# A change to a kernel

A Trainium2 kernel in raw Bass. Each change is traced through the code before it is run; then its result is given, and at the end why.

## The inputs

The reference program's inputs, by name, type and shape:

~~~text
x: float32 [8, 512, 512]
ctx_768: float32 [8, 512, 384]
L0_xattn_Wv: float32 [256, 512]
L0_xattn_bv: float32 [256]
L0_xattn_Wt: float32 [256, 384]
L0_xattn_bt: float32 [256]
L0_ffn_w1: float32 [2048, 512]
L0_ffn_conv_w: float32 [2048, 1, 3]
L0_ffn_conv_b: float32 [2048]
L0_ffn_w2: float32 [512, 2048]
L1_xattn_w_q: float32 [512, 512]
L1_xattn_b_q: float32 [512]
L1_xattn_w_k: float32 [384, 512]
L1_xattn_b_k: float32 [512]
L1_xattn_w_v: float32 [384, 512]
L1_xattn_b_v: float32 [512]
L1_xattn_w_o: float32 [512, 512]
L1_xattn_b_o: float32 [512]
L1_ffn_W_r: float32 [512, 512]
L1_ffn_W_k: float32 [512, 512]
L1_ffn_W_v: float32 [512, 512]
L1_ffn_mu_r: float32 [512]
L1_ffn_mu_k: float32 [512]
~~~

## The kernel

This version passes the check below. Parts that the changes do not touch are left out, as marked.

~~~python
from contextlib import ExitStack
import numpy as np
import concourse.bass as bass
from concourse import mybir
F32 = mybir.dt.float32
F16 = mybir.dt.float16
BF16 = mybir.dt.bfloat16
ALU = mybir.AluOpType
ACT = mybir.ActivationFunctionType
AX = mybir.AxisListType
P = 128
B, S, D = 8, 512, 512
DC, H0, F = 384, 256, 2048
NH, DH = 16, 32
TT = S // P
KD, KC, KH, KF = D // P, DC // P, H0 // P, F // P
# ... lines 17 to 28 left out
    def wait(self, eng, b, k):
        n = self.count(b, k)
        if isinstance(n, int) and n <= 1 + self.base:
            return
        eng.wait_ge(self.sem, n)
        if not isinstance(n, int) and eng.engine in (mybir.EngineType.Pool, mybir.EngineType.DVE, mybir.EngineType.SP):
            eng.nop(nofuse=True)
def starts():
    each = lambda names, value: {n: value for n in names.split()}
# ... lines 38 to 50 left out
def program(nc, x_d, ctx_d, wv_d, bv_d, wt_d, bt_d, w1_d, cw_d, cb_d, w2_d,
            wq_d, bq_d, wk_d, bk_d, wvv_d, bvv_d, wo_d, bo_d, wr_d, wkk_d, wvo_d, mur_d, muk_d, out_d):
    with ExitStack() as ctx:
# ... lines 54 to 77 left out
        with ExitStack() as ffn:
# ... lines 79 to 81 left out
            env.update(w1q=raw[0][:, 0:KD * F // 2].bitcast(F16), cb=fm("cb", [P, KF]), cwm=fm("cwm", [P, 3 * KF]),
# ... lines 83 to 99 left out
def norm_tools(env, a, sem, tally, load=None, parts=False):
# ... lines 101 to 130 left out
    def chunk(e, b, c, bank, src=None):
        for q in range(TT):
            last = e.transpose(bank[:, q * P:(q + 1) * P], (src or z)[:, q, c * P:(c + 1) * P], env["ident"][:, :])
        last.then_inc(s_T.sem, 1)
    def tensor(e, b, T, free, ready=None, src=None):
        (ready or s_z).wait(e, b, TT)
        for c in range(KD):
            free.wait(e, b, max(c - 1, 0))
            chunk(e, b, c, T[c % 2], src)
    if parts:
        return stats, moments, normalise, pool, chunk, tensor, s_T, s_z, s_rstd
# ... lines 142 to 161 left out
def cosine_attention(env, x_d, ctx_d, wv_d, bv_d, wt_d, bt_d, raw, w1_d, w2_d, cw_d, cb_d):
    nc, X, tile, banks, ident, ones = (env[k] for k in ("nc", "X", "tile", "banks", "ident", "ones"))
    with ExitStack() as ctx:
# ... lines 165 to 179 left out
        cw = sb("cw", [P, 3 * KF])
# ... lines 181 to 192 left out
        s_zh, s_zl = tally("zh", KD), tally("zl", KD)
# ... lines 194 to 201 left out
        stats, moments, normalise, ln_p, chunk, ln_t, s_T, s_z, s_rstd = norm_tools(env, a, sem, tally, s_x, parts=True)
# ... lines 203 to 233 left out
        def _(e):
# ... lines 235 to 245 left out
            def split(b, i):
# ... lines 247 to 263 left out
            def step(b, last):
                split(b, 0)
                split(b, 1)
# ... lines 267 to 269 left out
                split(b, 2)
                split(b, 3)
# ... lines 272 to 278 left out
        def _(e):
            def high(b, c):
                s_proj.wait(e, b, 0)
                s_T.wait(e, b, c + 1)
                e.activation(zh[:, c, :], T[c][:, :], ACT.Copy).then_inc(s_zh.sem, 1)
# ... lines 284 to 321 left out
            for c in range(KD):
                high(0, c)
# ... lines 324 to 340 left out
            def step(b, last):
# ... lines 342 to 352 left out
                if not last:
# ... lines 354 to 357 left out
                    for c in range(KD):
                        high(b + 1, c)
# ... lines 360 to 364 left out
        def _(e):
            def low(b, c):
                s_zh.wait(e, b, c + 1)
                e.tensor_tensor(zl[:, c, :], T[c][:, :], zh[:, c, :], ALU.subtract).then_inc(s_zl.sem, 1)
# ... lines 369 to 404 left out
            def low_f(c):
                s_zh.wait(e, B, c + 1)
                e.tensor_tensor(zl[:, c, :], T[c][:, :], zh[:, c, :], ALU.subtract).then_inc(s_zl.sem, 1)
# ... lines 408 to 432 left out
            for c in range(KD):
                low(0, c)
            def step(b, last):
# ... lines 436 to 460 left out
                for c in range(KD):
                    if not last:
                        low(b + 1, c)
# ... lines 464 to 474 left out
        def _(e):
            e.wait_ge(s_const, 4)
            def project(b, i):
# ... lines 478 to 481 left out
                if i == KH:
                    s_zl.wait(e, b, KD)
# ... lines 484 to 527 left out
                    last = e.matmul(DB[q][:, :], pl[:, m, rows], ph[:, KH + m, :], start=False, stop=(m == KH - 1))
                last.then_inc(s_dot.sem, 1)
            def total(i):
                e.wait_ge(s_ws, sum(PARTS) + 2 if i else PARTS[0] + 1)
                s_root.wait(e, B - 1 if i else 2, 2)
                e.matmul(NV[:, 8 + i:9 + i], ones[:, :], totals[:, i:i + 1], start=True, stop=True).then_inc(s_wp, 1)
            def transposed(b, c, prev=None):
                if c == 0:
                    if b == B:
                        s_r2.wait(e, 0, TT)
                    else:
                        s_z.wait(e, b, TT)
                if prev is not None and c < 2:
                    s_zl.wait(e, prev, c + 1)
                if prev is not None and c >= 2:
                    s_y.wait(e, prev, c - 1)
                (f_chunk if b == B else chunk)(e, 0 if b == B else b, c, T[c])
            for c in range(KD):
                transposed(0, c)
            e.wait_ge(s_lo, 1)
            def step(b, last):
                for i in range(2 * KH):
                    project(b, i)
                    if b == 3 and i == 0:
                        total(0)
                norms_t(b)
                dots_high(b, 0)
                dots_high(b, 1)
                norms_v(b, (0, 1))
                norms_v(b, (2, 3))
                dots_high(b, 2)
                dots_high(b, 3)
                for q in range(TT):
                    dots_low(b, q)
                if last:
                    total(1)
                for c in range(KD):
                    transposed(b + 1, c, b)
            steps(e, step)
def ternary_ffn(env, raw, w2_d, ctx_d, wq_d, wk_d):
    nc, X, banks, ident, ones = (env[k] for k in ("nc", "X", "banks", "ident", "ones"))
    tile = lambda b, q: env["tile"](0 if isinstance(b, int) and b == B else b, q)
    with ExitStack() as ctx:
        sb = lambda n, shape, dt=F32: ctx.enter_context(nc.sbuf_tensor("f_" + n, shape, dt))
        sem = lambda n: env["sems"]["f"][n]
        tally = lambda n, per, by=1: Tally(sem(n), per, by)
        z, mv, rstd = (env["f"][k] for k in ("z", "mv", "rstd"))
        am, s1, rs1, s_am, s_r1, s_r2 = (env[k] for k in ("am", "s1", "rs1", "f_am", "f_r1", "f_r2"))
        w1q, cb, cwm, wm, wr, nround, round_c = (env[k] for k in ("w1q", "cb", "cwm", "wm", "wr", "nround", "round_c"))
        w2q = sb("w2q", [P, KF * D], F16)
        w1raw, w2raw = raw
        NG, NQ = 8, 8
        pairs = w1raw[:, KD * F // 2:].rearrange("p (j s i) -> p j s i", s=S, i=2)
        gq = w2raw[:, 0:NQ * S].rearrange("p (j s) -> p j s", s=S)
        whole16 = w2raw[:, 0:NQ * S].bitcast(F16).rearrange("p (j s t) -> p j s t", s=S, t=2)
        others = w2raw[:, NQ * S:].rearrange("p (j s i) -> p j s i", s=S, i=2)
        zz, wq, wkv, cf, ch = (env[k] for k in ("zz", "wq", "wkv", "cf", "ch"))
        zh = lambda odd, c: (zz, wq)[odd][:, c * S:(c + 1) * S]
        zl = lambda odd, c: (zz, wq)[odd][:, (KD + c) * S:(KD + c + 1) * S]
        raw_q = w1q[:, 0:2 * KD * D].bitcast(F32)
        raw_k = w1q[:, 2 * KD * D:2 * (KD + KC) * D].bitcast(F32)
        next_h = (wq[:, 0:KD * D], wkv[:, 0:KC * D])
        next_l = (wq[:, KD * D:2 * KD * D], wkv[:, KC * D:2 * KC * D])
        nmr = sb("nmr", [P, TT])
        am2, q2, s2, rs2 = sb("am2", [P, TT]), sb("q2", [P, TT]), sb("s2", [P, TT]), sb("rs2", [P, 2, TT])
        slot32 = lambda x, k: env[x][:, 2 * k * S:2 * (k + 1) * S].bitcast(F32)
# ... lines 594 to 601 stand in the diff
        GROUPS = ((0, NG), (NG, 14), (14, KF))
        SHIFT = 1536.0
        RAISE = ROUND + 0x6600
        y = [slot32("wkv", 4), slot32("wkv", 5), slot32("cx", 0), slot32("cx", 1)]
        t = env["cx"][:, 2 * KC * S:4 * KC * S].bitcast(F32).rearrange("p (n s) -> p n s", s=S)
        shift = sb("shift", [P, 1])
        ident16, nshift, w2sum = sb("ident16", [P, P], F16), sb("nshift", [P, P], F16), sb("w2sum", [P, D], F16)
        HB, AB, OB = banks[0:3], banks[3], banks[4:8]
        NHB = len(HB)
        s_wd, s_ws, s_wt, s_wq, s_c = (sem(n) for n in ("wd", "ws", "wt", "wq", "c"))
        s_zh, s_zl = tally("zh", KD), tally("zl", KD)
        s_h, s_y, s_c1, s_g = (tally(n, KF) for n in ("h", "y", "c1", "g"))
        s_t, s_c3, s_pk = tally("t", NSPLIT), tally("c3", NSPLIT), tally("pk", 2 * len(GROUPS) - 1)
        s_c2 = tally("c2", len(DIRECT))
        s_aT, s_am2, s_rs2, s_bc, s_s2b = (tally(n, k) for n, k in
                                                 (("aT", 1), ("am2", 3), ("rs2", 1), ("bc", 1), ("s2b", 1)))
        s_u, s_gq = tally("u", KF), tally("gq", KF - len(BY_ACT))
        s_nmr, s_ga = tally("nmr", 2), tally("ga", len(BY_ACT))
        s_l2, s_res = tally("l2", KF + TT - 1), tally("res", TT)
        s_tm = sem("tm")
        stats, moments, normalise, ln_p, chunk, ln_t, s_T, s_z, s_rstd = env["f_norm"]
        def g(odd, j):
            return (others if odd and j < NG else pairs)[:, j // 2, :, j % 2]
        nsplit = lambda j: sum(i not in DIRECT for i in range(j))
        ndirect = lambda j: sum(i in DIRECT for i in range(j))
        on_act = lambda r: r in BY_ACT
# ... lines 628 to 634 stand in the diff
        def rounded(e, b, r):
            if on_act(r):
                s_ga.wait(e, b, nact(r + 1))
            else:
                s_gq.wait(e, b, r + 1 - nact(r + 1))
        def slot(e, b, r):
            if r < NQ:
                s_l2.wait(e, b - 1, r + NQ + 1 if r + NQ + 1 < KF else s_l2.per)
            else:
                s_l2.wait(e, b, r - NQ + 1)
        def steps(e, step, unrolled=False):
            step(0, 0, False, False, True, True)
            step(1, 1, True, False, True, True)
            if unrolled:
                for b in range(2, B - 2):
                    step(b, b % 2, True, True, True, True)
            else:
                with e.Fori(1, B // 2 - 1) as pair:
                    step(pair * 2, 0, True, True, True, True)
                    step(pair * 2 + 1, 1, True, True, True, True)
            step(B - 2, 0, True, True, True, True)
            step(B - 1, 1, True, True, False, False, True)
        block = ctx.enter_context(nc.Block())
        @block.sync
        def _(e):
            credit(e, env, "s")
            credit(e, env, "m")
            s_h.wait(e, B - 1, KF)
            for r, d in ((raw_q, wq_d), (raw_k, wk_d)):
                e.dma_start(r.rearrange("p (c n) -> p c n", n=D), d.rearrange("(c p) n -> p c n", p=P)).then_inc(s_wd, 16)
            e.wait_ge(s_wd, 32)
            s_g.wait(e, B - 1, KF)
            s_pk.wait(e, B - 1, s_pk.per)
            e.dma_start(cf, ctx_d[0:DC, :].rearrange("(c p) s -> p c s", p=P)).then_inc(s_wd, 16)
        @block.gpsimd
        def _(e):
            e.memset(shift[:, :], RAISE).then_inc(s_c, 1)
            e.memset(nshift[:, :], -SHIFT).then_inc(s_c, 1)
            def scaled(b, odd, r):
                if r == 0:
                    s_s2b.wait(e, b, 1)
                o = g(odd, ORDER[r])
                e.tensor_tensor(o, o, s2b[:, :], ALU.mult).then_inc(s_u.sem, 1)
            def tap(b, odd, j):
                s_t.wait(e, b, nsplit(j + 1))
                s_c1.wait(e, b, j + 1)
                o = y[j % NY][:, 0:S - 1]
                e.tensor_tensor(o, o, t[:, (nsplit(j) + odd) % NTP, 0:S - 1], ALU.add).then_inc(s_c3.sem, 1)
            def centre(b):
                s_rstd.wait(e, b, 1)
                e.tensor_tensor(nmr[:, :], mv[:, :, 0], rstd[:, :], ALU.mult).then_inc(s_nmr.sem, 1)
                s_nmr.wait(e, b, 1)
                e.tensor_scalar(nmr[:, :], nmr[:, :], -1.0, None, ALU.mult).then_inc(s_nmr.sem, 1)
            def step(b, odd, has_a, has_c, ahead, ahead2, extra=False):
                for j in range(KF):
                    if has_c:
                        for r in in_step(lambda r: SCALED[r] - KF, j):
                            scaled(b - 2, odd, r)
                    if has_a:
                        for r in in_step(lambda r: SCALED[r], j):
                            scaled(b - 1, 1 - odd, r)
                    if ahead2 and j == 9:
                        ln_p(e, b + 2)
                        centre(b + 2)
                    if j not in DIRECT:
                        tap(b, odd, j)
# ... lines 701 to 707 stand in the diff
            def high(b, odd, c, bank):
                s_h.wait(e, b - 1, 0)
                s_T.wait(e, b, c + 1)
                e.activation(zh(odd, c), bank[:, :], ACT.Copy).then_inc(s_zh.sem, 1)
            def middle(b, odd, j):
                s_g.wait(e, b, j - NY + 1)
                s_h.wait(e, b, j + 1)
                e.activation(y[j % NY], hb(odd, j), ACT.Identity, bias=cb[:, j:j + 1],
                             scale=cwm[:, 3 * j + 1:3 * j + 2]).then_inc(s_y.sem, 1)
            def late(b, odd, j):
                p = nsplit(j)
                s_c3.wait(e, b, p + 1 - NTP if odd or p >= NTP else min(p - 1, 0))
                e.activation(t[:, (p + odd) % NTP, 0:S - 1], hb(odd, j)[:, 1:S], ACT.Copy,
                             scale=cwm[:, 3 * j + 2:3 * j + 3]).then_inc(s_t.sem, 1)
            def silu(b, odd, j, reused):
                if j in DIRECT:
                    s_c1.wait(e, b, j + 1)
                else:
                    s_c3.wait(e, b, nsplit(j + 1))
                if reused:
                    if j < NG:
                        rounded(e, b - 2, NG + j)
                    else:
                        rounded(e, b - 1, j - NG)
                e.activation(g(odd, j), y[j % NY], ACT.Silu).then_inc(s_g.sem, 1)
            def whole(b, odd, r):
                slot(e, b, r)
                s_u.wait(e, b, r + 1)
                e.activation(gq[:, r % NQ, :], g(odd, ORDER[r]), ACT.Copy, bias=RAISE).then_inc(s_ga.sem, 1)
            def rescaled(b, q):
                s_am.wait(e, b, 3)
                e.activation(z[:, q, :], z[:, q, :], ACT.Copy, scale=s1[:, q:q + 1], bias=ROUND)\
                    .then_inc(s_r1.sem, 1)
            def normalised(b, q):
                s_nmr.wait(e, b, 2)
                s_T.wait(e, b, 0)
                e.activation(z[:, q, :], tile(b, q), ACT.Identity, bias=nmr[:, q:q + 1], scale=rstd[:, q:q + 1])\
                    .then_inc(s_z.sem, 1)
            def spread_out(b):
                s_u.wait(e, b, 0)
                s_bc.wait(e, b, 1)
                e.activation(s2b[:, :], AB[:, :], ACT.Copy).then_inc(s_s2b.sem, 1)
            def settled(i):
                e.wait_ge(s_wt, 2 * (i + 1))
                last = e.activation(w2q[:, i * F:(i + 1) * F], w2raw[:, i * F:(i + 1) * F], ACT.Copy, bias=-ROUND)
                if i == KD - 1:
                    last.then_inc(s_wq, 1)
            def step(b, odd, has_a, has_c, ahead, ahead2, extra=False):
                for j in range(KF):
                    mine = []
                    if has_c:
                        mine += [(b - 2, odd, r) for r in in_step(lambda r: act_step(r) - KF, j) if on_act(r)]
                    if has_a:
                        mine += [(b - 1, 1 - odd, r) for r in in_step(act_step, j) if on_act(r)]
                    middle(b, odd, j)
                    if j not in DIRECT:
                        late(b, odd, j)
                    for m in mine:
                        whole(*m)
                    if j >= 2:
                        silu(b, odd, j - 2, has_c if j - 2 < NG else has_a)
                    elif has_a:
                        silu(b - 1, 1 - odd, KF - 2 + j, has_c)
                    if has_a and j == 7:
                        spread_out(b - 1)
                    if not has_a and j < TT:
                        normalised(1, j)
                    if not has_a and j in (4, 6, 8, 10):
                        settled(j // 2 - 2)
                    if has_a and not has_c and j == 1:
                        e.wait_ge(s_ws, 1)
                        e.activation(w2sum[:, :], AB[:, :], ACT.Copy).then_inc(s_wq, 1)
                    if ahead2 and j >= 12:
                        normalised(b + 2, j - 12)
                    late_by = 0 if has_a else 2
                    if ahead and j - late_by in (4, 5):
# ... lines 784 to 797 stand in the diff
            for n, r in enumerate((raw_q, raw_k)):
                e.activation(next_h[n], r, ACT.Copy, scale=WS).then_inc(s_wq, 1)
            spread_out(B - 1)
            for r in range(KF):
                e.wait_ge(s_tm, r + 1)
                slot(e, B - 1, r)
                e.activation(gq[:, r % NQ, :], g(1, ORDER[r]), ACT.Copy, bias=RAISE).then_inc(s_ga.sem, 1)
            e.wait_ge(s_wd, 48)
            s_c3.wait(e, B - 1, NSPLIT)
            e.activation(ch, cf, ACT.Copy).then_inc(s_wq, 1)
        @block.vector
        def _(e):
            def ratio(i):
                piece = w2raw[:, i * F:(i + 1) * F]
                e.tensor_scalar(piece, piece, wr[:, 1:2], 1.0, ALU.mult, ALU.min).then_inc(s_wt, 1)
            def ternary(i):
                piece = w2raw[:, i * F:(i + 1) * F]
                e.wait_ge(s_wt, 2 * i + 1)
                e.tensor_scalar(piece, piece, -1.0, ROUND, ALU.max, ALU.add).then_inc(s_wt, 1)
            def token_scales(b):
                s_z.wait(e, b, TT)
                e.tensor_reduce(am[:, :], z[:, :, :], AX.X, ALU.max, apply_absolute_value=True).then_inc(s_am.sem, 1)
                s_am.wait(e, b, 1)
                e.tensor_scalar(rs1[:, :], am[:, :], 1e-5, 1.0 / 127.0, ALU.max, ALU.mult).then_inc(s_am.sem, 1)
                s_am.wait(e, b, 2)
                e.reciprocal(s1[:, :], rs1[:, :]).then_inc(s_am.sem, 1)
            def rescale(b, q):
                s_r1.wait(e, b, q + 1)
                e.tensor_scalar(z[:, q, :], z[:, q, :], ROUND, rs1[:, q:q + 1], ALU.subtract, ALU.mult)\
                    .then_inc(s_r2.sem, 1)
            def low(b, odd, c, bank):
                s_zh.wait(e, b, c + 1)
                e.tensor_tensor(zl(odd, c), bank[:, :], zh(odd, c), ALU.subtract).then_inc(s_zl.sem, 1)
            def whole(b, odd, r):
                slot(e, b, r)
                s_u.wait(e, b, r + 1)
                e.tensor_scalar(gq[:, r % NQ, :], g(odd, ORDER[r]), RAISE, None, ALU.add).then_inc(s_gq.sem, 1)
            def taps(b, odd, j):
                s_y.wait(e, b, j + 1)
                h, o = hb(odd, j), y[j % NY]
                if j in DIRECT:
                    e.scalar_tensor_tensor(o[:, 0:S - 1], h[:, 1:S], cwm[:, 3 * j + 2:3 * j + 3], o[:, 0:S - 1],
                                           ALU.mult, ALU.add).then_inc(s_c2.sem, 1)
                    s_c2.wait(e, b, ndirect(j + 1))
                else:
                    s_t.wait(e, b, nsplit(j + 1))
                e.scalar_tensor_tensor(o[:, 1:S], h[:, 0:S - 1], cwm[:, 3 * j:3 * j + 1], o[:, 1:S],
                                       ALU.mult, ALU.add).then_inc(s_c1.sem, 1)
            def largest(b, odd, k):
                lo, hi = GROUPS[k]
                s_g.wait(e, b, hi)
                if k == 0:
                    s_aT.wait(e, b, 0)
                    s_pk.wait(e, b, 0)
                elif k > 1:
                    s_pk.wait(e, b, 2 * k - 1)
                src = others if odd and k == 0 else pairs
                e.tensor_reduce(part[:, :] if k else top[:, :], src[:, lo // 2:hi // 2, :, :].rearrange("p j s i -> p s j i"),
                                AX.XY, ALU.max, apply_absolute_value=True).then_inc(s_pk.sem, 1)
                if k:
                    s_pk.wait(e, b, 2 * k)
                    e.tensor_tensor(top[:, :], top[:, :], part[:, :], ALU.max).then_inc(s_pk.sem, 1)
            def scales(b):
                s_aT.wait(e, b, 1)
                e.tensor_reduce(am2[:, :], AB[:, :].rearrange("p (q n) -> p q n", n=P), AX.X, ALU.max)\
                    .then_inc(s_am2.sem, 1)
                s_am2.wait(e, b, 1)
                e.tensor_scalar(q2[:, :], am2[:, :], 1e-5, 1.0 / 127.0, ALU.max, ALU.mult).then_inc(s_am2.sem, 1)
                s_am2.wait(e, b, 2)
                s_bc.wait(e, b, 0)
                e.reciprocal(s2[:, :], q2[:, :]).then_inc(s_am2.sem, 1)
            def residual(b, odd, q):
                s_rs2.wait(e, b, 1)
                s_l2.wait(e, b, KF + q)
                e.scalar_tensor_tensor(tile(b, q), OB[q][:, :], rs2[:, odd, q:q + 1], tile(b, q),
                                       ALU.mult, ALU.add).then_inc(s_res.sem, 1)
            def back(b, odd):
                s_am2.wait(e, b, 2)
                s_res.wait(e, b - 1, 0)
                e.tensor_scalar(rs2[:, odd, :], q2[:, :], wm[:, 1:2], None, ALU.mult)\
                    .then_inc(s_rs2.sem, 1)
            def step(b, odd, has_a, has_c, ahead, ahead2, extra=False):
                for j in range(KF):
                    taps(b, odd, j)
                    if has_c:
                        for r in in_step(lambda r: dve_step(r) - KF, j):
                            if not on_act(r):
                                whole(b - 2, odd, r)
                    if has_a:
                        for r in in_step(dve_step, j):
                            if not on_act(r):
                                whole(b - 1, 1 - odd, r)
                    if not has_a and j < 2 * KD:
                        (ternary if j % 2 else ratio)(j // 2)
                    if ahead and j == (0 if has_a else 3):
                        token_scales(b + 1)
                    if has_a and j == 1:
                        largest(b - 1, 1 - odd, 2)
                    if has_a and j == 3:
                        scales(b - 1)
                        back(b - 1, 1 - odd)
                    late_by = 0 if has_a else 2
                    if ahead and j - late_by in (4, 5):
                        rescale(b + 1, 2 * (j - late_by - 4))
# ... lines 902 to 913 stand in the diff
                        for q in in_step(lambda q: (4, 5, 6, 6)[q] if q < TT else -1, j):
                            stats(e, b + 2, q)
                        if j == 7:
                            moments(e, b + 2)
            for q in range(TT):
                stats(e, 1, q)
# ... lines 920 to 925 stand in the diff
            back(B - 1, 1)
            for q in range(TT):
                residual(B - 2, 0, q)
            e.wait_ge(s_s2b.sem, s_s2b.count(B - 1, 1))
            for r in range(KF):
                o = g(1, ORDER[r])
                e.tensor_tensor(o, o, s2b[:, :], ALU.mult).then_inc(s_tm, 1)
            s_T.wait(e, B, KD)
            for n, r in enumerate((raw_q, raw_k)):
                e.wait_ge(s_wq, 3 + n)
                e.scalar_tensor_tensor(next_l[n], r, WS, next_h[n], ALU.mult, ALU.subtract).then_inc(s_tm, 1)
            for q in range(TT):
                residual(B - 1, 1, q)
        @block.tensor
        def _(e):
            def linear1(b, odd, j):
                if j == 0:
                    s_zl.wait(e, b, KD)
                s_c1.wait(e, b, j + 1 - NHB if odd or j >= NHB else min(j - 1, 0))
                for c in range(KD):
                    cols = slice(c * F + j * P, c * F + (j + 1) * P)
                    e.matmul(hb(odd, j), w1q[:, cols], zh(odd, c), start=(c == 0), stop=False)
                    last = e.matmul(hb(odd, j), w1q[:, cols], zl(odd, c), start=False, stop=(c == KD - 1))
                last.then_inc(s_h.sem, 1)
            def maxima(b):
                s_pk.wait(e, b, s_pk.per)
                for q in range(TT):
                    last = e.transpose(AB[:, q * P:(q + 1) * P], top[:, q * P:(q + 1) * P], ident[:, :])
                last.then_inc(s_aT.sem, 1)
            def spread(b):
                s_am2.wait(e, b, 3)
                for q in range(TT):
                    last = e.matmul(AB[:, q * P:(q + 1) * P], s2[:, q:q + 1].to_broadcast([P, P]), ident[:, :],
                                    start=True, stop=True)
                last.then_inc(s_bc.sem, 1)
            def unshift():
                for q in range(TT):
                    e.matmul(OB[q][:, :], nshift[:, :], w2sum[:, :], start=True, stop=False)
            def products(r):
                for q in range(TT):
                    last = e.matmul(OB[q][:, :], whole16[:, r % NQ, q * P:(q + 1) * P, 0], w2q[:, ORDER[r] * D:(ORDER[r] + 1) * D],
# ... lines 967 to 999 stand in the diff
                        last.then_inc(s_ws, 1)
                    if has_a and j == 4:
                        if not has_c:
                            e.wait_ge(s_wq, 2)
                        maxima(b - 1)
# ... lines 1005 to 1014 stand in the diff
                linear2(B - 2, r)
            spread(B - 1)
            s_res.wait(e, B - 1, 0)
            unshift()
            for r in range(KF):
                e.wait_ge(s_ga.sem, s_ga.count(B - 1, r + 1))
                products(r)
def softmax_attention(env, ctx_d, bq_d, bk_d, wv_d, bv_d, wo_d, bo_d, wr_d, wkk_d, mur_d, muk_d):
    nc, X, tile, banks, pairs, ident, ones = (env[k] for k in ("nc", "X", "tile", "banks", "pairs", "ident", "ones"))
    UNITS = 4 * TT
    NSH = 12
    Q_AT = ((-1, -1, 1, 3), (-1, -1, 1, 3), (0, 1, 2, 3), (0, 1, 2, 3))
    K_AT = ((3, 5, 7), (5, 7, 7), (7, 7.5, 11), (3, 3.5, 5))
    V_AT = ({2: (7, 7.5, 9, 11), 3: (11.5, 11.5, 13, 15)}, {}, {}, {0: (7, 7, 9, 11), 1: (11, 11.5, 13, 15)})
    T_AT = (8, 11, 11.5, 14)
    O_AT = ({}, {3: ((0, 0),), 7.5: ((0, 1),), 9: ((0, 2),), 11: ((0, 3),), 12: ((1, 0),), 13: ((1, 1),), 15: ((1, 2),)},
            {-1: ((1, 3),), 3: ((2, 0),), 5: ((2, 1),), 7: ((2, 2),), 9: ((2, 3),), 11: ((3, 0),), 11.5: ((3, 1),), 13: ((3, 2),)},
            {-1: ((3, 3),)})
    RES_AT = ({}, {12: 0}, {0: 1, 9: 2}, {0: 3})
    STATS_AT, MOMENTS_AT, NORM_AT = {0: (0, 1, 2), 4: (3,)}, 4, (0, 1, 2, 3)
    DN_TILE, AN_AT = (1, 1, 1, 2), 12
    RC_AT = ({4: (0,), 8: (1,)}, {4: (0,), 10: (1,)}, {4: (0,), 10: (1,)}, {8: (0,), 12: (1,)})
    MIX_UNITS, XF_UNITS = (2, 4, 8, 10, 13), (3, 5, 9, 11)
    SLOT = (0, 4, 8, 4)
    END_BANK, END_UNITS = (6, 7, 2, 3), (8, 10, 12, 14)
    with ExitStack() as ctx:
        sb = lambda n, shape, dt=F32: ctx.enter_context(nc.sbuf_tensor("s_" + n, shape, dt))
        sem = lambda n: env["sems"]["s"][n]
        tally = lambda n, per, by=1: Tally(sem(n), per, by)
        z = sb("z", [P, TT, D])
        a = dict(st=sb("st", [P, TT, 6]), mv=sb("mv", [P, TT, 2]), ve=sb("ve", [P, TT]), rstd=sb("rstd", [P, TT]),
                 z=z)
        zz, cx, wq, wkv, mu, omu = (env[k] for k in ("zz", "cx", "wq", "wkv", "mu", "omu"))
        rows_of, zh, zl, cf, ch, cl = (env[k] for k in ("rows_of", "zh", "zl", "cf", "ch", "cl"))
        qkh = (rows_of(cx, 4 * KC, 4 * KC + 2), sb("qkh", [P, 2, S], F16))
        qkl = rows_of(cx, 4 * KC + 2, 4 * KC + 4)
        part_w = lambda x, k, i: x[:, i * k * D:(i + 1) * k * D]
        wh = dict(q=part_w(wq, KD, 0), k=part_w(wkv, KC, 0), v=part_w(wkv, KC, 2), o=sb("woh", [P, KD * D], F16)[:, :])
        wl = dict(q=part_w(wq, KD, 1), k=part_w(wkv, KC, 1), v=part_w(wkv, KC, 3), o=sb("wol", [P, KD * D], F16)[:, :])
        bq, bk, bv, bo = sb("bq", [P, NG]), sb("bk", [P, NG]), sb("bv", [P, NG]), sb("bo", [P, D])
        qkf = sb("qkf", [P, S])
        QA, KA = sb("QA", [P, NG, 4, S], F16), sb("KA", [P, NG, 4, S], F16)
        V = sb("V", [P, NG, TT, 4 * DH])
        mx, mrow = sb("mx", [P, 4, TT]), sb("mrow", [4 * TT, P], F16)
        E = sb("E", [P, 12, S])
        AT = sb("AT", [P, 2, S])
        ath, atl = sb("ath", [P, NG, S], F16), sb("atl", [P, NG, S], F16)
        zf = zz[:, :].bitcast(F32).rearrange("p (c s) -> p c s", s=S + 1)
        xh, xl = rows_of(cx, 0, 2 * KD), rows_of(cx, 2 * KD, 4 * KD)
        flat = lambda x: x.rearrange("p m h s -> p (m h s)").bitcast(F32)
        raw_k, raw_r = flat(QA[:, 0:2, :, :]), flat(QA[:, 2:4, :, :])
        part = [flat(KA[:, 0:1, :, :])[:, k * S:(k + 1) * S] for k in range(2)]
        xf = [flat(KA[:, 1:2, :, :])[:, k * S:(k + 1) * S] for k in range(2)] + [qkf[:, :]]
        HALF = KD * D // 2
        mixed_h = [(wq[:, 0:KD * D], wq[:, KD * D:]), (wkv[:, 0:KD * D], wkv[:, KD * D:2 * KD * D])]
        MX, MAXED, NUM, DEN, R6, R7 = banks[0:4], pairs[0:2], banks[4], banks[5], banks[6], banks[7]
        s_bank = lambda u, nxt: MX[u % (4 if nxt else 2)]
        q_bank = lambda m: 6 if m in (1, 2) else 7
        v_bank = lambda m: 7 if m == 1 else 6
        s_hi, s_lo, s_b, s_c = (sem(n) for n in ("hi", "lo", "b", "c"))
        s_raw = [sem(f"raw{i}") for i in range(4)]
        s_cf = tally("cf", 1, 16)
        s_zh, s_zl, s_ch, s_cl = tally("zh", KD), tally("zl", KD), tally("ch", KC), tally("cl", 1)
        s_p, s_qkf, s_qkh, s_qkl = (tally(n, 2 * NG) for n in ("p", "qkf", "qkh", "qkl"))
        s_vp, s_V = tally("vp", NG), tally("V", NG)
# ... lines 1080 to 1088 left out
        s_o, s_res, s_bo = tally("o", TT), tally("res", TT), tally("bo", TT)
# ... lines 1090 to 1092 left out
        stats, moments, normalise, ln_p, chunk, ln_t, s_T, s_z, s_rstd = norm_tools(norm_env, a, sem, tally, parts=True)
# ... lines 1094 to 1097 left out
        def group(b, m, ahead):
            return (b, m + ahead) if m + ahead < NG else (b + 1, m + ahead - NG)
# ... lines 1100 to 1115 left out
        def stack(e, b, m, w, which=range(12)):
# ... lines 1117 to 1121 left out
            high = qkh[m % 2]
            parts = ((high, high, qkl), (high, qkl, high))[w]
# ... lines 1124 to 1173 left out
        def _(e):
# ... lines 1175 to 1177 left out
            def low(b, m, w, f=qkf[:, :]):
                s_sh[(m - 1) % NG][w].wait(e, b, NSH if m else 0)
                s_qkh.wait(e, b, 2 * m + w + 1)
                e.tensor_tensor(qkl[:, w, :], f, qkh[m % 2][:, w, :], ALU.subtract).then_inc(s_qkl.sem, 1)
# ... lines 1182 to 1196 left out
            def step(b, m, first, last):
# ... lines 1198 to 1208 left out
                if proj:
                    low(*proj, 0)
# ... lines 1211 to 1215 left out
                if proj:
                    low(*proj, 1)
# ... lines 1218 to 1235 left out
            low(0, 0, 0)
            low(0, 0, 1, AT[:, 0, :])
# ... lines 1238 to 1240 left out
            low(0, 1, 0)
            low(0, 1, 1)
# ... lines 1243 to 1255 left out
        def _(e):
            def high(b, c, bank):
                s_p.wait(e, b, -1)
                s_T.wait(e, b, c + 1)
                e.activation(zh[:, c, :], bank[:, :], ACT.Copy).then_inc(s_zh.sem, 1)
# ... lines 1261 to 1326 left out
            def step(b, m, first, last):
# ... lines 1328 to 1347 left out
                elif div:
# ... lines 1349 to 1351 left out
                for u in range(UNITS):
# ... lines 1353 to 1357 left out
                    for c in range(KD):
                        if m == 1 and u <= T_AT[c] < u + 1:
                            if last:
                                shifted(c)
                            else:
                                high(b + 1, c, R7)
                    if last and m == 3 and u in MIX_UNITS:
                        mix(MIX_UNITS.index(u))
# ... lines 1366 to 1405 left out
        def _(e):
            def low(b, c, bank):
                s_zh.wait(e, b, c + 1)
                e.tensor_tensor(zl[:, c, :], bank[:, :], zh[:, c, :], ALU.subtract)\
                    .then_inc(s_zl.sem, 1)
# ... lines 1411 to 1422 left out
            def residual(b, q, bank=R6):
                s_bo.wait(e, b, q + 1)
                s_o.wait(e, b, q + 1)
                e.scalar_tensor_tensor(tile(b, q), bank[:, :], 1 / WS, tile(b, q), ALU.mult, ALU.add)\
                    .then_inc(s_res.sem, 1)
# ... lines 1428 to 1434 left out
            def step(b, m, first, last):
                proj, nxt, div, late = what(b, m, first, last)
                if last and m == 0:
                    s_res.wait(e, 1, 0)
                for u in range(UNITS):
                    if first and m == 0 and u == 5:
                        wvec(e, (1,))
                    if last and m == 3:
# ... lines 1443 to 1449 left out
                        if u in XF_UNITS:
                            mix(XF_UNITS.index(u))
                    if u in RES_AT[m] and not first:
                        residual(b - 1, RES_AT[m][u])
                    if nxt and u % 4 == 0:
                        maxima(*nxt, u // 4)
                    for c in range(KD):
                        if m == 1 and not last and u - 1 < T_AT[c] <= u:
                            low(b + 1, c, R7)
# ... lines 1459 to 1468 left out
                    if m == 1 and u in NORM_AT:
                        normalise(e, b + 1, (NORM_AT.index(u),))
# ... lines 1471 to 1479 left out
            high, low_r, raw_0 = mixed_h[1][0][:, :HALF], mixed_h[1][1][:, :HALF], raw_r[:, :HALF]
            e.tensor_scalar(high, raw_0, WS, None, ALU.mult).then_inc(s_lo, 1)
            e.wait_ge(s_lo, 5)
            e.scalar_tensor_tensor(low_r, raw_0, WS, high, ALU.mult, ALU.subtract).then_inc(s_lo, 1)
# ... lines 1484 to 1489 left out
            for q in range(TT):
                residual(B - 1, q, banks[END_BANK[q]])
# ... lines 1492 to 1495 left out
        def _(e):
# ... lines 1497 to 1504 left out
            def queries(b, m, w, c, bank=None):
                bank = bank or (7 if w else q_bank(m))
                n, k, xh, xl = (("q", KD, zh, zl), ("k", KC, ch, cl))[w]
                if c == 0:
                    if m == 0:
                        (s_zl, s_cl)[w].wait(e, b, (KD, 1)[w])
# ... lines 1511 to 1529 left out
            def maxima(b, m, q):
# ... lines 1531 to 1534 left out
                high = qkh[m % 2]
                for h in range(4):
                    head = slice(h * DH, (h + 1) * DH)
                    last = e.matmul(MX[h][:, :], high[head, 0, q * P:(q + 1) * P], high[head, 1, :], start=True, stop=True)
# ... lines 1539 to 1569 left out
            def transposed(b, c, end=False):
                if c == 0:
                    s_z.wait(e, b, TT)
                take(7)
                chunk(e, b, c, R7)
                reader[7] = (s_zh if end else s_zl, b, c + 1)
            def output(b, q, c, i=6, end=False):
                if end:
                    e.wait_ge(s_al.sem, s_al.count(b, c + 1) + (q if c == NG - 1 else 0))
                elif q == 0:
                    s_al.wait(e, b, c + 1)
                if c == 0:
# ... lines 1582 to 1586 left out
                    reader[i] = (s_res, b, q + 1)
# ... lines 1588 to 1592 left out
            def step(b, m, first, last):
# ... lines 1594 to 1596 left out
                def between(u):
                    if m == 1 and u in T_AT:
                        transposed(b + 1, T_AT.index(u), last)
# ... lines 1600 to 1613 left out
                    if last and m == NG - 1 and u in END_UNITS:
                        q = END_UNITS.index(u)
# ... lines 1616 to 1680 left out
            high, low = mixed_h[0]
            for c in range(KD):
                cols = slice(c * D, c * D + P)
                last = product(banks[0][:, :], lambda c: high[:, cols], lambda c: low[:, cols], lambda c: xh[:, c, :],
                               lambda c: xl[:, c, :], c, KD)
            last.then_inc(s_first_key, 1)
def channel_mix(env, wvo_d, out_d):
    nc, X, tile, banks, ident = (env[k] for k in ("nc", "X", "tile", "banks", "ident"))
    with ExitStack() as ctx:
# ... lines 1690 to 1729 left out
            def transposed(b):
                for q in range(TT):
                    cols = slice(q * P, (q + 1) * P)
                    s_zth.wait(e, b, q + 1)
                    e.dma_start_transpose(zTh[:, :, cols], zth[:, q, :]).then_inc(s_zT[q].sem, 16)
                    s_ztl.wait(e, b, q + 1)
                    e.dma_start_transpose(zTl[:, :, cols], ztl[:, q, :]).then_inc(s_zT[q].sem, 16)
# ... lines 1737 to 1782 left out
        def _(e):
            def high(b, q):
                s_z.wait(e, b, q + 1)
                e.activation(zth[:, q, :], z[:, q, :], ACT.Copy).then_inc(s_zth.sem, 1)
# ... lines 1787 to 1800 left out
            def keys(b, first=False):
                s_vp.wait(e, b, 0)
                for m in range(KD):
# ... lines 1804 to 1813 left out
                    if first and m < 2:
                        high(b + 1, 2 * m)
                        high(b + 1, 2 * m + 1)
# ... lines 1817 to 1820 left out
            def step(b, last, first=False):
                if not first and not last:
                    for q in range(TT):
                        high(b + 1, q)
# ... lines 1825 to 1838 left out
        def _(e):
# ... lines 1840 to 1849 left out
            def low(b, q):
                s_zth.wait(e, b, q + 1)
                e.tensor_tensor(ztl[:, q, :], z[:, q, :], zth[:, q, :], ALU.subtract).then_inc(s_ztl.sem, 1)
# ... lines 1853 to 1865 left out
            def step(b, nxt, after, first=False):
                if nxt:
                    for q in range(TT):
# ... lines 1869 to 1871 left out
                        low(b + 1, q)
# ... lines 1873 to 1937 left out
def kernel(**inputs):
# ... lines 1939 to 1945 left out
    laid = [
# ... lines 1947 to 1951 left out
        ("cw", g["L0_ffn_conv_w"].reshape(KF, P, 3).transpose(1, 0, 2).reshape(P, 3 * KF)),
# ... lines 1953 to 1971 left out
~~~

## The check

Each version is built for the chip and then run in the instruction-level simulator with its race detector on. The run must end, and the outputs must be finite and agree with the reference within bounds. A version can fail by a data race, a semaphore race, a deadlock, NaN or inf, wrong values, a read of memory that it has not written, or a refusal by the build. The simulator fills memory that was never written with NaN and refuses most reads of bytes that still belong to an earlier tile. The race detector takes semaphore waits and drains, with what follows from them, as order. Queue order serves between TensorE's matmuls and transposes, except in the row-tile case below; on another engine it does not order a compute instruction's write after an earlier compute instruction's read, whatever the distance. It also counts as data races, when nothing orders them, two engines on one PSUM bank and 32-partition quadrant, reads included; two matmuls from different row tiles of one tiling mode into one bank and quadrant; and two Pool instructions in which different Q7 cores both read or both write the same 16 partitions, the cores being counted from each operand's start partition. A wait on an engine's compute instruction covers its earlier compute instructions. Most reads of SBUF or PSUM bytes last written under another tensor's name are refused, padding included.

## Change 1, to the kernel above

~~~diff
--- before.py
+++ after.py
@@ -594,8 +594,9 @@
         part, top, s2b = slot32("cx", 2), slot32("cx", 6), slot32("cx", 7)
         NY, NTP = 4, 3
         ORDER = tuple(range(NG, KF)) + tuple(range(NG))
-        SCALED = (7, 8, 8, 9, 10, 10, 11, 12, 13, 14, 15, 15, 16, 17, 18, 19)
-        SECOND = (15, 16, 16, 17, 18, 18, 19, 20, 20, 21, 21, 22, 23, 23, 24, 25)
+        SCALED = (7, 8, 8, 9, 10, 10, 11, 12, 14, 15, 16, 17, 18, 19, 20, 21)
+        SECOND = (16, 17, 18, 19, 20, 21, 22, 22, 23, 24, 24, 25, 26, 27, 28, 29)
+        TURN_AT = (8, 10, 12, 14)
         DIRECT = (2, 3, 7, 9, 13, 14)
         NSPLIT = KF - len(DIRECT)
         BY_ACT = (0, 1, 2, 4, 5, 6, 7, 8, 10, 11, 12, 14)
@@ -628,7 +629,6 @@
         nact = lambda r: sum(i < r for i in BY_ACT)
         hb = lambda odd, j: HB[(j + odd) % NHB][:, :]
         first_bank = lambda c: banks[3 - c % 2]
-        zbank = lambda c: OB[c - 1] if c else AB
         in_step = lambda when, j: [r for r in range(KF) if when(r) == j]
         dve_step = lambda r: SCALED[r] + 1
         act_step = lambda r: SCALED[r] + 2
@@ -701,7 +701,7 @@
             ln_p(e, 1)
             centre(1)
             steps(e, step)
-            for r in (12, 13, 14, 15):
+            for r in range(10, KF):
                 scaled(B - 2, 0, r)
         @block.scalar
         def _(e):
@@ -784,14 +784,14 @@
                         rescaled(b + 1, 2 * (j - late_by - 4))
                         rescaled(b + 1, 2 * (j - late_by - 4) + 1)
                     if ahead or extra:
-                        for c in in_step(lambda c: (10, 11, 11, 12)[c] if c < KD else -1, j):
-                            high(b + 1, 1 - odd, c, zbank(c))
+                        if j in TURN_AT:
+                            high(b + 1, 1 - odd, TURN_AT.index(j), AB)
             e.wait_ge(s_c, 2)
             e.activation(ident16[:, :], ident[:, :], ACT.Copy).then_inc(s_c, 1)
             steps(e, step)
             silu(B - 1, 1, KF - 2, True)
             silu(B - 1, 1, KF - 1, True)
-            for r in (10, 11, 12, 14):
+            for r in (8, 10, 11, 12, 14):
                 whole(B - 2, 0, r)
             e.wait_ge(s_wd, 32)
             s_T.wait(e, B, KD)
@@ -902,12 +902,12 @@
                         rescale(b + 1, 2 * (j - late_by - 4) + 1)
                     if j in (10, 15):
                         largest(b, odd, (10, 15).index(j))
-                    if has_c and j in (8, 9):
-                        residual(b - 2, odd, 2 * (j - 8))
-                        residual(b - 2, odd, 2 * (j - 8) + 1)
                     if ahead or extra:
-                        for c in in_step(lambda c: (11, 11, 12, 12)[c] if c < KD else -1, j):
-                            low(b + 1, 1 - odd, c, zbank(c))
+                        if j in TURN_AT:
+                            low(b + 1, 1 - odd, TURN_AT.index(j), AB)
+                    if has_c and j == 14:
+                        for q in range(TT):
+                            residual(b - 2, odd, q)
                     if ahead2 and isinstance(b, int) and b == B - 2 and j == 0:
                         s_res.wait(e, 1, 0)
                     if ahead2:
@@ -920,6 +920,7 @@
             moments(e, 1)
             steps(e, step, unrolled=True)
             largest(B - 1, 1, 2)
+            whole(B - 2, 0, 9)
             whole(B - 2, 0, 13)
             whole(B - 2, 0, 15)
             scales(B - 1)
@@ -967,33 +968,28 @@
                                     start=False, stop=(r == KF - 1))
                     if r == KF - 1 or q == TT - 1:
                         last.then_inc(s_l2.sem, 1)
-            def linear2(b, r, split=False):
+            def linear2(b, r):
                 if r == 0:
                     s_res.wait(e, b, 0)
-                    if split:
-                        s_zl.wait(e, b + 2, KD)
                     unshift()
                 rounded(e, b, r)
                 products(r)
-            def transposed(b, c, has_c, extra):
+            def transposed(b, c, extra):
                 if c == 0:
                     (s_z if extra else s_r2).wait(e, b, TT)
                     s_s2b.wait(e, b - 1, 0)
-                elif has_c:
-                    s_res.wait(e, b - 3, c)
-                chunk(e, b, c, zbank(c))
+                else:
+                    s_zl.wait(e, b, c)
+                chunk(e, b, c, AB)
             def step(b, odd, has_a, has_c, ahead, ahead2, extra=False):
                 for j in range(KF):
                     linear1(b, odd, j)
                     if has_c:
                         for r in in_step(lambda r: SECOND[r] - KF, j):
                             linear2(b - 2, r)
-                    if has_a:
-                        for r in in_step(lambda r: SECOND[r], j):
-                            linear2(b - 1, r, ahead or extra)
                     if not has_a and j == 15:
                         e.wait_ge(s_wq, 1)
-                        s_zl.wait(e, b + 1, 1)
+                        s_zl.wait(e, b + 1, KD)
                         for i in range(KF):
                             last = e.matmul(AB[:, :], ident16[:, :], w2q[:, i * D:(i + 1) * D],
                                             start=(i == 0), stop=(i == KF - 1))
@@ -1005,10 +1001,10 @@
                     if has_a and j == 7:
                         spread(b - 1)
                     if ahead or extra:
-                        for c in in_step(lambda c: (10, 11, 12, 12)[c] if c < KD else -1, j):
-                            transposed(b + 1, c, has_c, extra)
+                        if j in TURN_AT:
+                            transposed(b + 1, TURN_AT.index(j), extra)
             steps(e, step)
-            for r in range(1, 13):
+            for r in range(13):
                 linear2(B - 2, r)
             maxima(B - 1)
             for r in range(13, KF):
~~~

### Trace

1. The diff, hunk by hunk.
- `SCALED`, `SECOND`: later trips for `scaled`, both `whole`s and `linear2`. New `TURN_AT = (8, 10, 12, 14)`.
- `zbank` goes, so the bank choice `OB[c-1]`/`AB` goes.
- Pool tail: `scaled(B - 2, 0, r)` for r 10..15.
- ACT: `high` at j in `TURN_AT`, always from `AB`; tail `whole` gains r = 8.
- DVE: `low` at `TURN_AT` from `AB`; the residuals of b-2 move from j = 8, 9 to j = 14; tail gains `whole(B - 2, 0, 9)`.
- PE: `linear2` loses `split` and its `s_zl` wait; `transposed` waits `s_zl.wait(e, b, c)` for c > 0 in place of `s_res`; `linear2(b - 1, ...)` goes; the w2sum step waits `s_zl` to KD; tail `linear2` starts at r = 0.

2. Do the new tables cover each r exactly once? `SCALED` below 16 holds r 0..9, run as b-1. The rest (16..21) run as b-2 at j 0..5, and the Pool tail supplies 10..15 for B-2. ACT uses `SCALED[r] + 2`: r = 8 falls on 16, so 8, 10, 11, 12, 14 slide to the next step or to the tail, which lists those five. DVE uses +1: r = 9, 13, 15 slide, and the tail lists them. `SECOND` runs from 16 to 29, so every `linear2` belongs to b-2, and `range(13)` followed by `range(13, KF)` covers B-2 at the end. Coverage is complete.

3. Is the gq ring still safe and free of a cycle? `slot` for r < 8 waits on product r+8 of the batch before. ACT `whole` r = 0 runs at j = 9, and product 8 at j = 7; r = 7 runs at j = 14, and product 15 at j = 13. For r >= 8, r = 9 on DVE at j = 0 needs product 1 at PE j = 1, whose `linear1` asks only for taps of the step before. r = 13 at DVE j = 4 needs product 5 at PE j = 5, where `linear1` wants `s_c1` 3, taps 0 to 2. r = 15 at DVE j = 6 needs product 7 at PE j = 6, which wants taps up to 3. No cycle appears in these.

4. Are OB and its residuals ordered? Products of b-2 end at PE j = 13, and `residual` at DVE j = 14 waits `s_l2.wait(e, b, KF + q)`. The next `linear2` r = 0 waits `s_res.wait(e, b, 0)` before `unshift`. Because transposes no longer write OB, the dropped `s_zl` wait in `linear2` has nothing left to protect there.

5. Is AB shared safely? In a step with `has_a`, `maxima(b - 1)` writes AB at j = 4, after `linear1` j = 0 has waited `s_zl.wait(e, b, KD)`, so the earlier `low` reads are over; each `low` waited on its `high`, so those reads are too. `spread` at j = 7 waits `s_am2` 3, which follows the AB reduction. The first transpose at j = 8 waits `s_s2b.wait(e, b - 1, 0)`, which covers `spread_out(b-1)`'s read. Between chunks, `s_zl.wait(e, b, c)` covers the reads of the preceding chunk. In step 0 the w2sum matmuls wait for all four `low`s. AB is ordered, with one chunk in flight at a time.

6. That serial chain has to be run against the other instructions on each queue. In step 0 (`has_a` false, `ahead` and `ahead2` true) at j = 8: PE waits `s_r2` 4 of batch 1; ACT `rescaled` and DVE `rescale` ran at j = 6, 7, so chunk(1, 0) goes. ACT `high(1, 1, 0, AB)` follows, and DVE `low` raises `s_zl` to 1 for batch 1. At j = 10: chunk 1 passes on `s_zl` 1, then `high` and `low` raise it to 2.

7. Step 0, j = 12. PE: chunk 2 needs `s_zl` 2, which holds, so `s_T` reaches 3 of batch 1. ACT's order inside the trip is `middle`, `late`, the wholes, `silu`, then `if ahead2 and j >= 12: normalised(b + 2, j - 12)`, and only afterwards `if j in TURN_AT: high(...)`. Can `normalised(2, 0)` proceed?

8. `normalised` carries `s_T.wait(e, b, 0)` with b = 2, which means every chunk of batch 1, because z is one buffer that the transposes read. The other waits, `high`'s `s_T.wait(e, b, c + 1)` and `s_T.wait(e, B, KD)`, show one increment per chunk and KD = 4 per batch. The body of `count` is left out, but these uses fix its meaning. So ACT needs chunk(1, 3) before its first `normalised`.

9. Chunk(1, 3) is issued by PE at j = 14 after `s_zl.wait(e, 1, 3)`. The third `s_zl` increment is `low(1, 1, 2, AB)` on DVE at j = 12, which waits `s_zh.wait(e, 1, 3)`. That increment comes from `high(1, 1, 2, AB)` on ACT at j = 12, which stands behind `normalised(2, 0)` in ACT's queue. The Trainium skill (PSUM page) states that the ScalarE queue is strict FIFO, so the later `high` cannot overtake.

10. Does another writer of `s_T` or `s_zh` break the ring? In this block `s_T` rises only by `chunk` in `transposed`, and `s_zh` only by `high`. The printed cosine block supplies batch 0's values, which do not count towards batch 1. The ring is therefore ACT normalised(2,0) → PE chunk(1,3) → DVE low(1,2) → ACT high(1,2), closed by ACT program order. Before the change, chunk c = 3 had its own bank and waited on `s_res` only, so PE could issue it without ACT's `high`; the new `s_zl` wait adds the missing edge.

11. Would a middle trip differ? With `has_a` and `has_c`, the same two lines at j = 12 stand in the same order, so each step with `ahead2` would stop alike. The last two steps differ only through their flags, and step 0 comes before them.

12. Ranking. Tables, gq ring, AB sharing and tails hold. The cycle is certain on any schedule and is met in step 0 of the ternary block at j = 12, before any FFN output is written. No earlier race was found on the printed lines. The forecast is a deadlock among ACT, PE and DVE.

Verdict before the run: it deadlocks (chance of passing: 3 in 100).

### Result

The version deadlocked.

~~~text
DeadlockException: Deadlock detected!
simulate(): machine quiescent with 37 timeline(s) still parked — deadlock:
  core 0 I-2364: parked on SemWait { wait: SyncWait { sync_type: semaphore, id: 150, ant_name: Some("f_h"), wait_mode: sem_ge_imm, wait_value: Some(129), wait_reg: None }, receive_overhead_ns: 0 }
  core 0 I-2420: parked on SemWait { wait: SyncWait { sync_type: semaphore, id: 154, ant_name: Some("f_t"), wait_mode: sem_ge_imm, wait_value: Some(11), wait_reg: None }, receive_overhead_ns: 8 }
  core 0 I-2982: parked on SemWait { wait: SyncWait { sync_type: semaphore, id: 146, ant_name: Some("f_T"), wait_mode: sem_ge_imm, wait_value: Some(9), wait_reg: None }, receive_overhead_ns: 8 }
  core 0 I-4487: parked on SemWait { wait: SyncWait { sync_type: semaphore, id: 169, ant_name: Some("f_zh"), wait_mode: sem_ge_imm, wait_value: Some(8), wait_reg: None }, receive_overhead_ns: 7 }
[cut]
~~~

## Trying a fix

Steps 7 to 9 found this ring. `f_T` at 9 is the wait of `normalised(2, 0)` for both batches' eight chunks, start value 1 included; `f_zh` at 8 is `low(1, 1, 2, AB)` waiting for three `high`s of batch 1. A repair must finish all turns before trip 12.

~~~diff
--- before.py
+++ after.py
@@ -597,5 +597,5 @@
         SCALED = (7, 8, 8, 9, 10, 10, 11, 12, 14, 15, 16, 17, 18, 19, 20, 21)
         SECOND = (16, 17, 18, 19, 20, 21, 22, 22, 23, 24, 24, 25, 26, 27, 28, 29)
-        TURN_AT = (8, 10, 12, 14)
+        TURN_AT = (8, 9, 10, 11)
         DIRECT = (2, 3, 7, 9, 13, 14)
         NSPLIT = KF - len(DIRECT)
~~~

The last chunk now stands at trip 11 on PE and needs only `low` of trip 10, so `normalised` at trip 12 finds `s_T` complete. AB still carries one chunk at a time, after `spread` at trip 7. The new risk is a ring with the `whole`s: at ACT and DVE trips 9 to 11 they need products up to r = 11, issued by PE by trip 9, which closes none. A fault hidden in later batches or the tails remains possible. Chance of passing: 88 in 100.

The patched version passed the check.

The run confirms that the patch cures the ring; the patched version was not run on a chip. It gives up the free trip between turns. "A repair must finish all turns before trip 12" is too strong: `high` placed ahead of `normalised` would also break this ring, untested here. "needs only `low` of trip 10" omits PE's earlier `linear1` wait on `s_c1`.

## Why change 1 failed

The rule comes from the code and the skill: ScalarE is strict FIFO, so a `high` that stands behind a parked `normalised` cannot pass it.

The original also put `normalised` before `high` inside a trip, but `high` of chunk 2 stood at trip 11, ahead of the first `normalised` at trip 12; the change moved it to trip 12, behind it. Only `high` of chunk 3 stood behind it before, and chunk 3 had its own bank, `zbank(3)`, and in step 0 no wait after c = 0. By the code and the FIFO rule a chip would hang too (not run).

The trace in hindsight. The forecast of a deadlock was right; steps 7 to 9 decided it. False in step 10: chunk 3 "waited on `s_res` only"; in step 0 `has_c` is False, so it had no wait there. False in step 11: "The last two steps differ only through their flags"; step B - 2 has the same flags as the middle trips and differs from them by a DVE wait, `s_res.wait(e, 1, 0)` at j = 0; only B - 1 has other flags. Step 8 rested on the left-out body of `count`; the message's values confirm four per batch plus one.

To carry over. When transposed chunks that had separate banks are made to share one bank, and each chunk fills it, each after the first must be ordered after the previous chunk's readers (here by the `s_zl` wait); check that no reader stands, in its in-order engine's queue, behind an instruction that waits for the later chunks.
